# A change to a kernel

A Trainium2 kernel in Tile. Each change is traced through the code before it is run; then its result is given, and at the end why.

## The inputs

From the reference program:

~~~python
kernel_name = 'mk_gnn_ffn_d4_gnn_r8_32a928'
~~~

The reference program's inputs, by name, type and shape:

~~~text
x: float32 [256, 768]
src: int32 [4096]
dst: int32 [4096]
edge_type_3: int32 [4096]
L0_gnn_query_embs: float32 [8, 64, 768]
L0_gnn_W_rel1: float32 [3, 768, 768]
L0_gnn_W_root1: float32 [768, 768]
L0_gnn_b1: float32 [768]
L0_gnn_W_rel2: float32 [3, 768, 768]
L0_gnn_W_root2: float32 [768, 768]
L0_gnn_b2: float32 [768]
L0_gnn_Wg: float32 [768, 1536]
L0_gnn_bg: float32 [768]
L0_gnn_Wq: float32 [768, 1536]
L0_gnn_bq: float32 [768]
L0_ffn_g1: float32 [768]
L0_ffn_b1: float32 [768]
L0_ffn_g2: float32 [768]
L0_ffn_b2: float32 [768]
L0_ffn_Wr: float32 [768]
L0_ffn_br: float32 []
L0_ffn_Wq: float32 [768, 768]
L0_ffn_bq: float32 [768]
L0_ffn_Wk: float32 [768, 768]
L0_ffn_bk: float32 [768]
L0_ffn_Wv: float32 [768, 768]
L0_ffn_bv: float32 [768]
L0_ffn_Wo: float32 [768, 768]
L0_ffn_bo: float32 [768]
L0_ffn_Wm: float32 [768, 768]
L0_ffn_bm: float32 [768]
L0_ffn_W1: float32 [768, 384]
L0_ffn_bf1: float32 [384]
L0_ffn_W2: float32 [384, 768]
L0_ffn_bf2: float32 [768]
L1_gnn_W1: float32 [768, 1024]
L1_gnn_a_src1: float32 [4, 256]
L1_gnn_a_dst1: float32 [4, 256]
L1_gnn_b1: float32 [1024]
L1_gnn_g1: float32 [1024]
L1_gnn_be1: float32 [1024]
L1_gnn_Wr1: float32 [768, 1024]
L1_gnn_br1: float32 [1024]
L1_gnn_W2: float32 [1024, 768]
L1_gnn_a_src2: float32 [1, 768]
L1_gnn_a_dst2: float32 [1, 768]
L1_gnn_b2: float32 [768]
L1_gnn_g2: float32 [768]
L1_gnn_be2: float32 [768]
L1_gnn_Wr2: float32 [1024, 768]
L1_gnn_br2: float32 [768]
L1_ffn_Wr: float32 [8, 768]
L1_ffn_Wi: float32 [8, 384, 768]
L1_ffn_bi: float32 [8, 384]
L1_ffn_Wo: float32 [8, 768, 384]
L1_ffn_bo: float32 [8, 768]
L2_gnn_W1: float32 [1024, 768]
L2_gnn_att_src1: float32 [8, 128]
L2_gnn_att_dst1: float32 [8, 128]
L2_gnn_b1: float32 [1024]
L2_gnn_W2: float32 [768, 1024]
L2_gnn_att_src2: float32 [1, 768]
L2_gnn_att_dst2: float32 [1, 768]
L2_gnn_b2: float32 [768]
L2_ffn_gate_w: float32 [8, 768]
L2_ffn_gate_b: float32 [8]
L2_ffn_W1: float32 [8, 768, 768]
L2_ffn_B1: float32 [8, 768]
L2_ffn_W3: float32 [8, 768, 768]
L2_ffn_B3: float32 [8, 768]
L2_ffn_W2: float32 [8, 384, 768]
L2_ffn_B2: float32 [8, 768]
L2_ffn_Ws1: float32 [768, 768]
L2_ffn_Bs1: float32 [768]
L2_ffn_Ws3: float32 [768, 768]
L2_ffn_Bs3: float32 [768]
L2_ffn_Ws2: float32 [384, 768]
L2_ffn_Bs2: float32 [768]
L3_gnn_W: float32 [64, 64]
L3_gnn_attn_l: float32 [1, 12, 64]
L3_gnn_attn_r: float32 [1, 12, 64]
L3_gnn_W_res: float32 [64, 64]
L3_ffn_W_qkv: float32 [2304, 768]
L3_ffn_b_qkv: float32 [2304]
L3_ffn_W_gate: float32 [8, 768]
L3_ffn_b_gate: float32 [8]
L3_ffn_A: float32 [8, 16, 768]
L3_ffn_B_lora: float32 [8, 2304, 16]
L3_ffn_W_proj: float32 [768, 768]
L3_ffn_b_proj: float32 [768]
~~~

## The kernel

This version passes the check below. Parts that the changes do not touch are left out, as marked.

~~~python
from contextlib import ExitStack
import concourse.bass as bass
import concourse.tile as tile
from concourse import mybir
from concourse._compat import with_exitstack
from concourse.masks import make_identity
F32 = mybir.dt.float32
BF16 = mybir.dt.bfloat16
F16 = mybir.dt.float16
I32 = mybir.dt.int32
AF = mybir.ActivationFunctionType
OP = mybir.AluOpType
AX = mybir.AxisListType
P = 128
N = 256
NC = 2
D = 768
KD = D // P
NE = 4096
NREL = 3
NB, LQ = 8, 64
NPB = N // NB
EPS = 1e-5
BIG = 1e30
QSCALE = 0.125
COLS = [
# ... lines 27 to 32 left out
COL_AT = {}
NCOL = 0
# ... lines 35 to 37 left out
SMALL = [("L0_ffn_br", 1), ("L2_ffn_gate_b", 8), ("L3_ffn_b_gate", 8)]
SMALL_AT = {}
NSMALL = 0
# ... lines 41 to 44 left out
def graph_ffn_stack_kernel(ctx: ExitStack, tc: tile.TileContext, a: dict, out: bass.AP):
    nc = tc.nc
    const = ctx.enter_context(tc.tile_pool(name="const", bufs=1))
    small = ctx.enter_context(tc.tile_pool(name="small", bufs=3))
    wpool = ctx.enter_context(tc.tile_pool(name="weights", bufs=4))
    pools = {}
    def psum_pools(stack, banks, pairs):
        pools["ps"] = stack.enter_context(tc.tile_pool(name="psum", bufs=banks, space=bass.MemoryType.PSUM))
        pools["acc"] = stack.enter_context(tc.tile_pool(name="psacc", bufs=pairs, space=bass.MemoryType.PSUM))
    def bank(name="ps"):
        return pools["ps"].tile([P, 512], F32, tag="ps", name=name)
    def acc2(name="acc"):
        return pools["acc"].tile([P, 2, 512], F32, tag="acc", name=name)
    first_psum = ExitStack()
    psum_pools(first_psum, 2, 3)
    def st(shape, name, dtype=F32):
        return small.tile(shape, dtype, tag=name, name=name)
    def load_w(src, name):
        K, M = src.shape
        kc = K // P
        view = src.rearrange("(c p) n -> p c n", p=P)
        if kc * M <= KD * D:
            t = wpool.tile([P, kc, M], F32, tag="w", name=name)
            nc.sync.dma_start(t, view)
            return lambda k, lo, hi: t[:, k, lo:hi]
        if kc > KD:
            h = kc // 2
            ts = []
            for i in range(2):
                t = wpool.tile([P, h, M], F32, tag="w", name=f"{name}_{i}")
                nc.sync.dma_start(t, view[:, i * h:(i + 1) * h, :])
                ts.append(t)
            return lambda k, lo, hi: ts[k // h][:, k % h, lo:hi]
        h = M // 2
        ts = []
        for i in range(2):
            t = wpool.tile([P, kc, h], F32, tag="w", name=f"{name}_{i}")
            nc.sync.dma_start(t, view[:, :, i * h:(i + 1) * h])
            ts.append(t)
        return lambda k, lo, hi: ts[lo // h][:, k, lo - (lo // h) * h:hi - (lo // h) * h]
    def mm_t(ps, w, lo, xT, kcs, start=True, stop=True):
        for k in range(kcs):
            nc.tensor.matmul(ps, w(k, lo, lo + P), xT[:, k, :], start=start and k == 0, stop=stop and k == kcs - 1)
    def mm_n(acc, w, xT, kcs, c, m, stop=True):
        h = m // 2
        for i in range(2):
            for k in range(kcs):
                nc.tensor.matmul(acc[:, i, :h], xT[:, k, c * P:(c + 1) * P], w(k, i * h, (i + 1) * h),
                                 start=k == 0, stop=stop and k == kcs - 1)
    def halves(t):
        return t.rearrange("p (a n) -> p a n", a=2)
    x = const.tile([P, NC, D], F32, name="x")
    nc.sync.dma_start(x, a["x"].rearrange("(c p) d -> p c d", p=P))
    ids = const.tile([P, 3, NE // P], I32, name="ids")
    for i, n in enumerate(("src", "dst", "edge_type_3")):
        nc.sync.dma_start(ids[:, i, :], a[n].rearrange("(p c) -> p c", p=P))
    cols = const.tile([P, NCOL], F32, name="cols")
    nc.gpsimd.dma_start(cols, a["cols"])
    smalls = const.tile([P, NSMALL], F32, name="smalls")
    nc.gpsimd.dma_start(smalls, a["smalls"].partition_broadcast(P))
    def col(name, i):
        at = COL_AT[name] + i
        return cols[:, at:at + 1]
    qcols = const.tile([P, 2, KD], F32, name="qcols")
    for i, n in enumerate(("L0_ffn_bq", "L3_ffn_b_qkv")):
        nc.vector.tensor_scalar(qcols[:, i, :], cols[:, COL_AT[n]:COL_AT[n] + KD], QSCALE, None, op0=OP.mult)
    ident = const.tile([P, P], F32, name="ident")
    make_identity(nc, ident)
    ones = const.tile([P, P], F32, name="ones")
    nc.vector.memset(ones, 1.0)
    tri_i = const.tile([P, 8, 8], I32, name="tri_i")
    nc.gpsimd.iota(tri_i, pattern=[[1, 8], [-1, 8]], base=0, channel_multiplier=0)
    tri = const.tile([P, 8, 8], F32, name="tri")
    nc.vector.tensor_scalar(tri, tri_i, 0.0, None, op0=OP.is_gt)
    eps_t = const.tile([P, 1], F32, name="eps_t")
    nc.vector.memset(eps_t, EPS)
    def layernorm(src, dst, d, g=None, b=None):
        nch = 2
        w = d // nch
        stats = st([P, NC, nch, 6], "ln_stats")
        mv = st([P, NC, 2], "ln_mv")
        rs = st([P, NC], "ln_rs")
        for c in range(NC):
            for j in range(nch):
                nc.vector.bn_stats(stats[:, c, j, :], src[:, c, j * w:(j + 1) * w])
            nc.vector.bn_aggr(mv[:, c, :], stats[:, c, :, :])
        nc.scalar.activation(rs, mv[:, :, 1], AF.Sqrt, bias=eps_t)
        nc.vector.reciprocal(rs, rs)
        for c in range(NC):
            nc.vector.tensor_scalar(dst[:, c, :], src[:, c, :], mv[:, c, 0:1], rs[:, c:c + 1],
                                    op0=OP.subtract, op1=OP.mult)
            if g is not None:
                nc.vector.tensor_tensor(dst[:, c, :], dst[:, c, :], g, OP.mult)
                nc.vector.tensor_tensor(dst[:, c, :], dst[:, c, :], b, OP.add)
    def to_t(src, dst, kcs):
        for k in range(0, kcs, 2):
            ps = bank("ps_tr").rearrange("p (k n) -> p k n", k=2)
            for j in range(2):
                for c in range(NC):
                    nc.tensor.transpose(ps[:, j, c * P:(c + 1) * P], src[:, c, (k + j) * P:(k + j + 1) * P], ident)
            nc.scalar.copy(dst[:, k:k + 2, :], ps)
    def row_bcast(dst, col_of, n):
        for i in range(0, n, 2):
            w = min(2, n - i)
            ps = bank("ps_row").rearrange("p (k n) -> p k n", k=2)
            for j in range(w):
                for c in range(NC):
                    nc.tensor.matmul(ps[:, j, c * P:(c + 1) * P], col_of(c, i + j).to_broadcast([P, P]), ident,
                                     start=True, stop=True)
            nc.scalar.copy(dst[:, i:i + w, :], ps[:, :w, :])
# ... lines 155 to 168 left out
    def softmax8(v):
        m = st([P, NC], "sm_m")
        nc.vector.tensor_reduce(m, v, AX.X, OP.max)
        nc.vector.tensor_tensor(v, v, m[:, :, None].to_broadcast([P, NC, 8]), OP.subtract)
        nc.scalar.activation(v, v, AF.Exp)
    def normalize8(v):
        s = st([P, NC], "sm_s")
        nc.vector.tensor_reduce(s, v, AX.X, OP.add)
        nc.vector.reciprocal(s, s)
        nc.vector.tensor_tensor(v, v, s[:, :, None].to_broadcast([P, NC, 8]), OP.mult)
    def router(xT, wr):
        wrt = st([P, KD, 8], "router_w")
        nc.sync.dma_start(wrt, wr.rearrange("(c p) e -> p c e", p=P))
        ps = bank("ps_router")
        for c in range(NC):
            for k in range(KD):
                nc.tensor.matmul(ps[:, c * 8:(c + 1) * 8], xT[:, k, c * P:(c + 1) * P], wrt[:, k, :],
                                 start=k == 0, stop=k == KD - 1)
        lg = st([P, NC, 8], "router_l")
        nc.vector.tensor_copy(lg, ps[:, :16].rearrange("p (c e) -> p c e", c=NC))
        return lg
    def attention(pool, qT, kT, v, ctxT):
        def weigh(hp):
            acc = acc2("lg_acc")
            lg = acc.rearrange("p j (c n) -> p j c n", c=NC)
            for c in range(NC):
                for j in range(2):
                    r = slice(j * 64, (j + 1) * 64)
                    nc.tensor.matmul(lg[:, j, c, :], qT[r, hp, c * P:(c + 1) * P], kT[r, hp, :], start=True, stop=True)
            m = st([P, 2, NC], "at_m")
            nc.vector.tensor_reduce(m, lg, AX.X, OP.max, negate=True)
            pr = pool.tile([P, 2, NC, N], F32, tag="at_p", name="at_p", bufs=3)
            s = st([P, 2, NC], "at_s")
# ... lines 202 to 210 left out
        def mix(hp, pr):
            pt = pool.tile([P, 2, NC, N], F32, tag="at_pt", name="at_pt", bufs=2)
# ... lines 213 to 230 left out
    def gat(pool, xl, H, C, asrc, adst, cnt, neg, clamp, post):
        hc = H * C
        a2 = st([P, 2, NC, H], f"gat_a{H}")
        for w, row in enumerate((asrc, adst)):
            for c in range(NC):
                tmp = pool.tile([P, hc], F32, tag="gat_tmp", name="gat_tmp")
                nc.vector.tensor_tensor(tmp, xl[:, c, :], row, OP.mult)
                nc.vector.tensor_reduce(a2[:, w, c, :], tmp.rearrange("p (h c) -> p h c", h=H), AX.X, OP.add)
        arow = pool.tile([P, H, N], F32, tag="gat_row", name="gat_row", bufs=1)
        row_bcast(arow, lambda c, i: a2[:, 0, c, i:i + 1], H)
        for d in range(NC):
            z = pool.tile([P, H, N], F32, tag="gat_z", name="gat_z", bufs=2)
            e = pool.tile([P, H, N], F32, tag="gat_e", name="gat_e", bufs=1 if H > 8 else 2)
# ... lines 244 to 256 left out
            pt = pool.tile([P, H, NC, P], F32, tag="gat_z", name="gat_pt", bufs=2)
# ... lines 258 to 274 left out
    def scaled(dst, acc, rs, H, C):
        half = H * C // 2
        if H == 1:
            nc.vector.tensor_scalar(halves(dst), acc[:, :, :half], rs, None, op0=OP.mult)
            return
        h2 = H // 2
        for i in range(2):
            nc.vector.tensor_tensor(
                dst[:, i * half:(i + 1) * half].rearrange("p (h c) -> p h c", h=h2),
                acc[:, i, :half].rearrange("p (h c) -> p h c", h=h2),
                rs[:, i * h2:(i + 1) * h2, None].to_broadcast([P, h2, C]), OP.mult)
    rel_ctx = ExitStack()
    relT = rel_ctx.enter_context(tc.tile_pool(name="relp", bufs=1)).tile([P, NC, NREL, N], F32, name="relT")
    cnt = const.tile([P, NC, N], F32, name="cnt")
    pin = tc.keep_in_program_order
    with tc.tile_pool(name="g0", bufs=1) as g0, tc.tile_pool(name="g0t", bufs=3) as g0t, \
            tc.tile_pool(name="g0w", bufs=5) as g0w:
        def wtile(name, shape):
            n = shape[0] * shape[1]
            return g0w.tile([P, 2048], F32, tag="z", name=name)[:, :n].rearrange("p (a b) -> p a b", a=shape[0])
        xn = wtile("xn", (NC, D))
        layernorm(x, xn, D)
        hT = g0t.tile([P, KD, N], F32, tag="t", name="xT")
        to_t(xn, hT, KD)
        def z_of(w, hT, z, c):
            acc = acc2("z_acc")
            mm_n(acc, w, hT, KD, c, D)
            nc.scalar.copy(halves(z[:, c, :]), acc[:, :, :384])
        ws = [load_w(a["L0_gnn_W_rel1"][r], "w_rel") for r in range(NREL)]
        w_root = load_w(a["L0_gnn_W_root1"], "w_root")
        qT = g0.tile([P, KD, NB * LQ], F32, name="qT")
        nc.sync.dma_start(qT, a["L0_gnn_qT"].rearrange("(c p) n -> p c n", p=P))
        bg = g0.tile([P, KD], F32, name="bg")
        nc.sync.dma_start(bg, a["L0_gnn_bg"].rearrange("(c p) -> p c", p=P))
        zs0 = [wtile("z", (NC, D)) for _ in range(NREL)]
        pieces = [(r, c) for r in range(NREL) for c in range(NC)]
        with tc.tile_pool(name="graph", bufs=1) as gp, tc.tile_pool(name="onehot", bufs=5) as oh:
            iota_i = gp.tile([P, NREL * N], I32, name="iota_i")
            nc.gpsimd.iota(iota_i, pattern=[[1, NREL * N]], base=0, channel_multiplier=0)
            idf = gp.tile([P, 3, NE // P], F32, name="idf")
            nc.vector.tensor_copy(idf, ids)
            key = gp.tile([P, NE // P], F32, name="key")
            nc.vector.scalar_tensor_tensor(key, idf[:, 2, :], float(N), idf[:, 1, :], op0=OP.mult, op1=OP.add)
            iota_h = gp.tile([P, NREL * N], F16, name="iota_h")
# ... lines 319 to 321 left out
            for e in range(NE // P):
                src1 = oh.tile([P, N], BF16, name="src1")
                nc.vector.tensor_scalar(src1, iota_h[:, :N], idf[:, 0, e:e + 1], None, op0=OP.is_equal)
                key1 = oh.tile([P, NREL * N], BF16, name="key1")
# ... lines 326 to 330 left out
                if e % 8 == 7:
                    r, c = pieces.pop(0)
                    z_of(ws[r], hT, zs0[r], c)
            for s in range(NC):
                nc.vector.tensor_copy(halves(relT[:, s, :, :].rearrange("p r n -> p (r n)")), accs[s][:, :, :384])
            deg = acc2("deg")
# ... lines 337 to 341 left out
            allT = gp.tile([P, NC, N], F32, name="allT")
            nc.vector.tensor_tensor(allT, relT[:, :, 0, :], relT[:, :, 1, :], OP.add)
            nc.vector.tensor_tensor(allT, allT, relT[:, :, 2, :], OP.add)
            rdeg = gp.tile([P, NREL, N], F32, name="rdeg")
# ... lines 346 to 349 left out
            for r, c in pieces:
                z_of(ws[r], hT, zs0[r], c)
# ... lines 352 to 357 left out
        gt = gate_ctx.enter_context(tc.tile_pool(name="gate", bufs=1))
        ga = gt.tile([P, NB, D], BF16, name="ga")
        gb = gt.tile([P, 2, NB, D], BF16, name="gb")
        sela = gt.tile([P, 8, LQ], BF16, name="sela")
        selb = gt.tile([P, 2, 8, LQ], BF16, name="selb")
# ... lines 363 to 365 left out
        nodes = gt.tile([P, 16], F32, name="nodes")
# ... lines 367 to 371 left out
        def split3(ps, w, name):
            t = g0w.tile([P, 2048], F32, tag="z", name=name)
            rest = t[:, :w]
            parts = t[:, D:D + 3 * w // 2].bitcast(BF16).rearrange("p (s d) -> p s d", s=3)
            if w == D:
                first, r2 = halves(parts[:, 0, :]), halves(rest)
            else:
                first, r2 = parts[:, 0, :], rest
            nc.scalar.copy(first, ps)
            nc.vector.tensor_tensor(r2, ps, first, OP.subtract)
            nc.scalar.copy(parts[:, 1, :], rest)
            nc.vector.tensor_tensor(parts[:, 2, :], rest, parts[:, 1, :], OP.subtract)
            return parts
        def qg_steps(w, halves_of):
            for c, i in halves_of:
                fs = slice(i * 384, (i + 1) * 384)
                ps = bank("ps_qg")[:, :384]
                for k in range(KD):
                    pin(nc.tensor.matmul(ps, qT[:, k, c * P:(c + 1) * P], w(k, i * 384, (i + 1) * 384),
                                         start=k == 0, stop=k == KD - 1))
                    if k == KD - 1:
                        parts = split3(ps, 384, "qg")
                        for j in range(2):
                            b, r = c * 2 + j, slice(j * 64, (j + 1) * 64)
                            nc.sync.dma_start(ga[0:64, b, fs], parts[r, 0, :])
                            nc.sync.dma_start(ga[64:P, b, fs], parts[r, 1, :])
                            for u in range(2):
                                nc.sync.dma_start(gb[0:64, u, b, fs], parts[r, 2, :])
                    yield
        for layer in range(2):
            bias = ("L0_gnn_b1", "L0_gnn_b2")[layer]
            if layer == 0:
                zs, w = zs0, w_root
            else:
                zs = []
                for r in range(NREL):
                    w = load_w(a["L0_gnn_W_rel2"][r], "w_rel")
                    z = wtile("z", (NC, D))
                    for c in range(NC):
                        z_of(w, hT, z, c)
                    zs.append(z)
                w = load_w(a["L0_gnn_W_root2"], "w_root")
            gT = g0t.tile([P, KD, N], F32, tag="t", name="gT")
            for o in range(KD):
                ps = bank("ps_rgcn")[:, :N]
                mm_t(ps, w, o * P, hT, KD, stop=False)
# ... lines 418 to 422 left out
            hT = gT
            later = iter(())
            if layer == 0:
                w_gb = load_w(a["L0_gnn_WgBT"], "w_gb")
                todo = [(c, i) for c in range(NB // 2) for i in range(2)]
                for _ in qg_steps(w_gb, todo[:3]):
                    pass
                later = qg_steps(w_gb, todo[3:])
            w = load_w(a["L0_gnn_WgAT"], "w_ga")
            for c in range(NC):
                acc = acc2("hg_acc")
                mm_n(acc, w, hT, KD, c, D)
                parts = split3(acc[:, :, :384], D, "hg")
                for j in range(4):
                    for u in range(2):
                        for i in range(3):
                            n0 = j * NPB + u * 16
                            nc.sync.dma_start(gb[64 + i * 16:80 + i * 16, u, c * 4 + j, :], parts[n0:n0 + 16, i, :])
            qiT = g0t.tile([P, KD, N], F32, tag="t", name="qiT")
            q_ps = {}
            def form(b, f):
                fs = slice(f * P, (f + 1) * P)
                g = wtile("gate", (NPB, LQ))
                for u in range(2):
                    acc = acc2("gate_acc")
                    for i in range(2):
                        pin(nc.tensor.matmul(acc[:, i, :], ga[:, b, fs], sela, start=True, stop=False))
                        pin(nc.tensor.matmul(acc[:, i, :], gb[0:112, u, b, fs], selb[0:112, i], start=False, stop=True))
                    next(later, None)
                    pin(nc.scalar.activation(g[:, u * 16:(u + 1) * 16, :].rearrange("p n l -> p (n l)"),
                                             acc.rearrange("p a n -> p (a n)"), AF.Sigmoid, bias=bg[:, f:f + 1]))
                return g
            def total(b, f, g):
                pin(nc.vector.tensor_reduce(qiT[:, f, b * NPB:(b + 1) * NPB], g, AX.X, OP.add))
            units = [(b, f) for b in range(NB) for f in range(KD)]
            waiting = []
            for n, (b, f) in enumerate(units):
                if f == 0:
                    q_ps[b] = bank("ps_q")[:, :KD * LQ].rearrange("p (k l) -> p k l", k=KD)
                    nc.scalar.copy(q_ps[b], qT[:, :, b * LQ:(b + 1) * LQ])
                g = form(b, f)
                if n % 3 != 2:
                    q = qT[:, f, None, b * LQ:(b + 1) * LQ].to_broadcast([P, NPB, LQ])
                    pin(nc.gpsimd.tensor_tensor(g, g, q, OP.mult))
                    waiting.append((b, f, g))
                    continue
                late, waiting = waiting, []
                if n > 2:
                    total(*before)
                total(*late[0])
                pin(nc.vector.tensor_tensor(g, g, q_ps[b][:, f, None, :].to_broadcast([P, NPB, LQ]), OP.mult))
# ... lines 474 to 476 left out
            wa = load_w(a["L0_gnn_WqAT"], "w_qa")
            wb = load_w(a["L0_gnn_WqBT"], "w_qb")
            nT = g0t.tile([P, KD, N], F32, tag="t", name="nT")
            for o in range(KD):
                ps = bank("ps_alpha")[:, :N]
                mm_t(ps, wa, o * P, hT, KD, stop=False)
                mm_t(ps, wb, o * P, qiT, KD, start=False)
                two = wtile("two", (2, N))
                al, th = two[:, 0, :], two[:, 1, :]
                nc.scalar.activation(al, ps, AF.Sigmoid, bias=col("L0_gnn_bq", o))
                nc.scalar.activation(th, qiT[:, o, :], AF.Tanh)
                nc.vector.tensor_tensor(th, th, hT[:, o, :], OP.subtract)
                nc.vector.tensor_tensor(th, th, al, OP.mult)
                nc.vector.tensor_tensor(nT[:, o, :], th, hT[:, o, :], OP.add)
            hT = nT
        gate_ctx.close()
        for c in range(NC):
            acc = acc2("h_acc")
            for k in range(KD):
                nc.tensor.transpose(acc[:, k // 3, (k % 3) * P:(k % 3 + 1) * P], hT[:, k, c * P:(c + 1) * P], ident)
            nc.vector.tensor_tensor(halves(x[:, c, :]), acc[:, :, :384], halves(x[:, c, :]), OP.add)
    first_psum.close()
    psum_pools(ctx, 4, 2)
    rel_ctx.close()
    rows = ctx.enter_context(tc.tile_pool(name="rows", bufs=6))
    masks = ctx.enter_context(tc.tile_pool(name="masks", bufs=1))
    neg = masks.tile([P, NC, N], F32, name="neg")
    cnt1 = masks.tile([P, NC, N], F32, name="cnt1")
    neg1 = masks.tile([P, NC, N], F32, name="neg1")
    def row(name):
        src = a[name]
        t = rows.tile([P, 1024], F32, tag="row", name="row")[:, :src.shape[0]]
        nc.gpsimd.dma_start(t, src.partition_broadcast(P))
        return t
    with tc.tile_pool(name="f0", bufs=4) as f0, tc.tile_pool(name="f0t", bufs=5) as f0t, \
            tc.tile_pool(name="f0a", bufs=3) as f0a:
        def nat(name):
            return f0.tile([P, NC, D], F32, tag="nat", name=name)
        def tr(name):
            return f0t.tile([P, KD, N], F32, tag="t", name=name)
# ... lines 517 to 520 left out
        nT = tr("nT")
        to_t(nrm, nT, KD)
        before = f0a.tile([P, NC, N], F32, name="before", bufs=1)
        for c in range(NC):
            bi = f0a.tile([P, N], I32, name="before_i", bufs=2)
            nc.gpsimd.iota(bi, pattern=[[1, N]], base=-c * P, channel_multiplier=-1)
            nc.vector.tensor_scalar(before[:, c, :], bi, 0.0, None, op0=OP.is_lt)
        ps = bank("ps_score")[:, :N]
        for k in range(KD):
            nc.tensor.matmul(ps, col("L0_ffn_Wr", k).to_broadcast([P, P]), nT[:, k, :], start=k == 0, stop=k == KD - 1)
        sc = f0a.tile([P, N], F32, name="sc", bufs=1)
        at = SMALL_AT["L0_ffn_br"]
        nc.scalar.activation(sc, ps, AF.Sigmoid, bias=smalls[:, at:at + 1])
        own = f0a.tile([P, NC], F32, name="own", bufs=1)
        mask = f0a.tile([P, NC], F32, name="mask", bufs=1)
        keep = f0a.tile([P, NC], F32, name="keep", bufs=1)
        wcol = f0a.tile([P, NC], F32, name="wcol", bufs=1)
        for c in range(NC):
            t1 = f0a.tile([P, N], F32, name="t1", bufs=2)
            t2 = f0a.tile([P, N], F32, name="t2", bufs=2)
# ... lines 541 to 554 left out
        ps = bank("ps_pool")
# ... lines 556 to 559 left out
        pooled = f0a.tile([P, KD], F32, name="pooled", bufs=1)
# ... lines 561 to 623 left out
    with tc.tile_pool(name="g1", bufs=1) as g1, tc.tile_pool(name="g1a", bufs=2) as g1a:
        hc = 1024
        xn = g1.tile([P, NC, D], F32, name="xn1")
        layernorm(x, xn, D)
        h0T = g1.tile([P, KD, N], F32, name="h0T")
        to_t(xn, h0T, KD)
        w = load_w(a["L1_gnn_W1"], "w_g1")
        xl = g1.tile([P, NC, hc], F32, name="xl1")
# ... lines 632 to 635 left out
        h1 = g1.tile([P, NC, hc], F32, name="h1")
        asrc, adst, b1 = row("L1_gnn_a_src1"), row("L1_gnn_a_dst1"), row("L1_gnn_b1")
        def post(d, acc, rs):
            scaled(h1[:, d, :], acc, rs, 4, 256)
            nc.vector.tensor_tensor(h1[:, d, :], h1[:, d, :], b1, OP.add)
# ... lines 641 to 649 left out
        h1T = g1.tile([P, 8, N], F32, name="h1T")
        to_t(h1, h1T, 8)
        w = load_w(a["L1_gnn_W2"], "w_g2")
        xl2 = g1.tile([P, NC, D], F32, name="xl2")
# ... lines 654 to 657 left out
        h2 = g1.tile([P, NC, D], F32, name="h2")
        asrc, adst, b2 = row("L1_gnn_a_src2"), row("L1_gnn_a_dst2"), row("L1_gnn_b2")
        def post(d, acc, rs):
            scaled(h2[:, d, :], acc, rs, 1, D)
            nc.vector.tensor_tensor(h2[:, d, :], h2[:, d, :], b2, OP.add)
# ... lines 663 to 672 left out
    def add_acc(accs):
        for c in range(NC):
            nc.vector.tensor_tensor(halves(x[:, c, :]), accs[c][:, :, :384], halves(x[:, c, :]), OP.add)
    def weights_t(pool, cw, n, name):
        cwT = pool.tile([n, N], F32, name=name)
        nc.vector.memset(cwT, 1.0)
        ps = bank("ps_cw")
        for c in range(NC):
            nc.tensor.transpose(ps[:8, c * P:(c + 1) * P], cw[:, c, :], ident)
        nc.vector.tensor_copy(cwT[:8, :], ps[:8, :N])
        return cwT
    def down(accs, gT, w, first):
        for c in range(NC):
            for i in range(2):
                for k in range(3):
                    nc.tensor.matmul(accs[c][:, i, :384], gT[:, k, c * P:(c + 1) * P],
                                     w(k, i * 384, (i + 1) * 384), start=first and k == 0, stop=False)
    def down_bias(accs, cwT, b):
        for c in range(NC):
            for i in range(2):
                nc.tensor.matmul(accs[c][:, i, :384], cwT[:, c * P:(c + 1) * P], b[:, i * 384:(i + 1) * 384],
                                 start=False, stop=True)
    with tc.tile_pool(name="f1", bufs=1) as f1, tc.tile_pool(name="f1a", bufs=3) as f1a:
        xn = f1.tile([P, NC, D], F32, name="xn2")
        layernorm(x, xn, D)
        xT = f1.tile([P, KD, N], F32, name="xT2")
        to_t(xn, xT, KD)
        bo = f1.tile([8, D], F32, name="bo1")
# ... lines 701 to 706 left out
        wrow = f1.tile([P, 8, N], F32, name="wrow1")
# ... lines 708 to 710 left out
        for e in range(8):
            wi = load_w(a["L1_ffn_WiT"][e], "w_i")
            wo = load_w(a["L1_ffn_WoT"][e], "w_o")
            gT = f1a.tile([P, 3, N], F32, name="gT1")
# ... lines 715 to 722 left out
    with tc.tile_pool(name="g2", bufs=1) as g2, tc.tile_pool(name="g2a", bufs=2) as g2a:
        hc = 1024
        xn = g2.tile([P, NC, D], F32, tag="n", name="xn3")
        layernorm(x, xn, D)
        xT = g2.tile([P, 8, N], F32, tag="t", name="xT3")[:, :KD, :]
        to_t(xn, xT, KD)
        w = load_w(a["L2_gnn_W1T"], "w_g3")
        xl = g2.tile([P, NC, hc], F32, tag="l", name="xl3")
# ... lines 731 to 734 left out
        h1 = g2.tile([P, NC, hc], F32, name="h3")
        asrc, adst, b1 = row("L2_gnn_att_src1"), row("L2_gnn_att_dst1"), row("L2_gnn_b1")
        def post(d, acc, rs):
            scaled(h1[:, d, :], acc, rs, 8, 128)
            nc.vector.tensor_tensor(h1[:, d, :], h1[:, d, :], b1, OP.add)
            nc.vector.tensor_scalar(h1[:, d, :], h1[:, d, :], 0.0, None, op0=OP.max)
        gat(g2a, xl, 8, 128, asrc, adst, cnt, neg, OP.add, post)
        h1T = g2.tile([P, 8, N], F32, tag="t", name="h3T")
        to_t(h1, h1T, 8)
        w = load_w(a["L2_gnn_W2T"], "w_g4")
        xl2 = g2.tile([P, NC, D], F32, tag="n", name="xl4")
# ... lines 746 to 749 left out
        h2 = g2.tile([P, NC, hc], F32, tag="l", name="h4")[:, :, :D]
        asrc, adst, b2 = row("L2_gnn_att_src2"), row("L2_gnn_att_dst2"), row("L2_gnn_b2")
        def post(d, acc, rs):
            scaled(h2[:, d, :], acc, rs, 1, D)
            nc.vector.tensor_tensor(h2[:, d, :], h2[:, d, :], b2, OP.add)
            nc.vector.tensor_tensor(x[:, d, :], x[:, d, :], h2[:, d, :], OP.add)
        gat(g2a, xl2, 1, D, asrc, adst, cnt, neg, OP.add, post)
    with tc.tile_pool(name="f2", bufs=1) as f2, tc.tile_pool(name="f2a", bufs=3) as f2a:
        xn = f2.tile([P, NC, D], F32, name="xn4")
        layernorm(x, xn, D)
        xT = f2.tile([P, KD, N], F32, name="xT4")
        to_t(xn, xT, KD)
        b2 = f2.tile([9, D], F32, name="b2")
# ... lines 763 to 767 left out
        at = SMALL_AT["L2_ffn_gate_b"]
        s8 = st([P, NC, 8], "s8")
        nc.vector.tensor_tensor(s8, cw, smalls[:, None, at:at + 8].to_broadcast([P, NC, 8]), OP.add)
        sg = st([P, NC, 4], "sg")
# ... lines 772 to 780 left out
        wrow = f2.tile([P, 8, N], F32, name="wrow2")
# ... lines 782 to 784 left out
        for e in range(9):
# ... lines 786 to 792 left out
            gT = f2a.tile([P, 3, N], F32, name="gT2")
            for o in range(3):
# ... lines 795 to 798 left out
                h = f2a.tile([P, 2, N], F32, name="hsw")
# ... lines 800 to 806 left out
                sgm = f2a.tile([P, N], F32, name="sgm")
# ... lines 808 to 815 left out
    with tc.tile_pool(name="g3", bufs=1) as g3, tc.tile_pool(name="g3a", bufs=2) as g3a:
        xn = g3.tile([P, NC, D], F32, tag="n", name="xn5")
        layernorm(x, xn, D)
        xT = g3.tile([P, KD, N], F32, name="xT5")
        to_t(xn, xT, KD)
        bd = g3.tile([P, 2, P], F32, name="bd")
# ... lines 822 to 825 left out
        ft = g3.tile([P, NC, D], F32, name="ft")
        res = g3.tile([P, NC, D], F32, name="res")
# ... lines 828 to 834 left out
        h = g3.tile([P, NC, D], F32, tag="n", name="h5")
        def post(d, acc, rs):
            scaled(h[:, d, :], acc, rs, 12, 64)
            nc.vector.tensor_tensor(h[:, d, :], h[:, d, :], res[:, d, :], OP.add)
            nc.vector.scalar_tensor_tensor(x[:, d, :], h[:, d, :], 0.0, x[:, d, :], op0=OP.max, op1=OP.add)
        gat(g3a, ft, 12, 64, row("L3_gnn_attn_l"), row("L3_gnn_attn_r"), cnt, neg, OP.max, post)
    with tc.tile_pool(name="f3", bufs=1) as f3, tc.tile_pool(name="f3a", bufs=3) as f3a:
        xn = f3.tile([P, NC, D], F32, name="xn6")
        layernorm(x, xn, D)
        xT = f3.tile([P, KD, N], F32, name="xT6")
        to_t(xn, xT, KD)
        wa = load_w(a["L3_ffn_AT"], "w_a")
        bl = f3.tile([P, 3 * D], F32, name="bl")
        nc.sync.dma_start(bl, a["L3_ffn_BT"])
        cw = router(xT, a["L3_ffn_W_gateT"])
        at = SMALL_AT["L3_ffn_b_gate"]
# ... lines 851 to 856 left out
        ad = f3.tile([P, NC, P], F32, name="ad")
        ps = bank("ps_ad").rearrange("p (c n) -> p c n", c=4)
# ... lines 859 to 865 left out
        adT = f3.tile([P, N], F32, name="adT")
        ps = bank("ps_adT")[:, :N]
# ... lines 868 to 870 left out
        aT = f3.tile([P, KD, N], F32, name="aT6")
        kT = f3.tile([P, KD, N], F32, name="kT6")
# ... lines 873 to 883 left out
        v = f3.tile([P, NC, D], F32, name="v6")
# ... lines 885 to 895 left out
        cT = f3.tile([P, KD, N], F32, name="cT6")
# ... lines 897 to 908 left out
    def split(w, axis):
        return np.concatenate([np.take(w, range(0, w.shape[axis], 2), axis), np.take(w, range(1, w.shape[axis], 2), axis)], axis)
# ... lines 911 to 949 left out
def kernel(**inputs):
# ... lines 951 to 954 left out
    for name, v in _laid_out(inputs).items():
        arrays[f"in_{name}"] = v
        args[name] = nc.dram_tensor(f"in_{name}", v.shape, mybir.dt.from_np(v.dtype), kind="ExternalInput").ap()
    out = nc.dram_tensor("out_0", (N, D), F32, kind="ExternalOutput").ap()
# ... lines 959 to 963 left out
~~~

## The check

Each version is built for the chip and then run in the instruction-level simulator with its race detector on. The run must end, and the outputs must be finite and agree with the reference within bounds. A version can fail by a data race, a semaphore race, a deadlock, NaN or inf, wrong values, a read of memory that it has not written, or a refusal by the build. The simulator fills memory that was never written with NaN and refuses most reads of bytes that still belong to an earlier tile. Tile gives a tile its slot at its first write; tiles of one tag take their slots in the order in which the code first writes them, while other ready work may be reordered; a deadlock over slots is found when the kernel is built. The race detector takes semaphore waits and drains, with what follows from them, as order. Queue order serves between TensorE's matmuls and transposes, except in the row-tile case below; on another engine it does not order a compute instruction's write after an earlier compute instruction's read, whatever the distance. It also counts as data races, when nothing orders them, two engines on one PSUM bank and 32-partition quadrant, reads included; two matmuls from different row tiles of one tiling mode into one bank and quadrant; and two Pool instructions in which different Q7 cores both read or both write the same 16 partitions, the cores being counted from each operand's start partition. A wait on an engine's compute instruction covers its earlier compute instructions. Most reads of SBUF or PSUM bytes last written under another tensor's name are refused, padding included.

## Change 1, to the kernel above

~~~diff
--- before.py
+++ after.py
@@ -45,20 +45,20 @@
 def graph_ffn_stack_kernel(ctx: ExitStack, tc: tile.TileContext, a: dict, out: bass.AP):
     nc = tc.nc
     const = ctx.enter_context(tc.tile_pool(name="const", bufs=1))
-    small = ctx.enter_context(tc.tile_pool(name="small", bufs=3))
+    small = ctx.enter_context(tc.tile_pool(name="small", bufs=2))
     wpool = ctx.enter_context(tc.tile_pool(name="weights", bufs=4))
-    pools = {}
-    def psum_pools(stack, banks, pairs):
-        pools["ps"] = stack.enter_context(tc.tile_pool(name="psum", bufs=banks, space=bass.MemoryType.PSUM))
-        pools["acc"] = stack.enter_context(tc.tile_pool(name="psacc", bufs=pairs, space=bass.MemoryType.PSUM))
+    psum = ctx.enter_context(tc.tile_pool(name="psum", bufs=1, space=bass.MemoryType.PSUM))
+    psacc = ctx.enter_context(tc.tile_pool(name="psacc", bufs=2, space=bass.MemoryType.PSUM))
+    turn = [0]
+    def one_bank(tag, name):
+        return psum.tile([P, 512], F32, tag=tag, name=name, bufs=2 if tag == "al" else 1)
     def bank(name="ps"):
-        return pools["ps"].tile([P, 512], F32, tag="ps", name=name)
+        turn[0] += 1
+        return one_bank(("al", "sd", "al", "qy")[turn[0] % 4], name)
     def acc2(name="acc"):
-        return pools["acc"].tile([P, 2, 512], F32, tag="acc", name=name)
-    first_psum = ExitStack()
-    psum_pools(first_psum, 2, 3)
-    def st(shape, name, dtype=F32):
-        return small.tile(shape, dtype, tag=name, name=name)
+        return psacc.tile([P, 2, 512], F32, tag="acc", name=name)
+    def st(shape, name, dtype=F32, bufs=2):
+        return small.tile(shape, dtype, tag=name, name=name, bufs=bufs)
     def load_w(src, name):
         K, M = src.shape
         kc = K // P
@@ -110,8 +110,6 @@
         nc.vector.tensor_scalar(qcols[:, i, :], cols[:, COL_AT[n]:COL_AT[n] + KD], QSCALE, None, op0=OP.mult)
     ident = const.tile([P, P], F32, name="ident")
     make_identity(nc, ident)
-    ones = const.tile([P, P], F32, name="ones")
-    nc.vector.memset(ones, 1.0)
     tri_i = const.tile([P, 8, 8], I32, name="tri_i")
     nc.gpsimd.iota(tri_i, pattern=[[1, 8], [-1, 8]], base=0, channel_multiplier=0)
     tri = const.tile([P, 8, 8], F32, name="tri")
@@ -195,10 +193,10 @@
                 for j in range(2):
                     r = slice(j * 64, (j + 1) * 64)
                     nc.tensor.matmul(lg[:, j, c, :], qT[r, hp, c * P:(c + 1) * P], kT[r, hp, :], start=True, stop=True)
-            m = st([P, 2, NC], "at_m")
+            m = st([P, 2, NC], "at_m", bufs=3)
             nc.vector.tensor_reduce(m, lg, AX.X, OP.max, negate=True)
             pr = pool.tile([P, 2, NC, N], F32, tag="at_p", name="at_p", bufs=3)
-            s = st([P, 2, NC], "at_s")
+            s = st([P, 2, NC], "at_s", bufs=3)
             for j in range(2):
                 for c in range(NC):
                     nc.scalar.activation(pr[:, j, c, :], lg[:, j, c, :], AF.Exp, bias=m[:, j, c:c + 1],
@@ -287,27 +285,34 @@
     relT = rel_ctx.enter_context(tc.tile_pool(name="relp", bufs=1)).tile([P, NC, NREL, N], F32, name="relT")
     cnt = const.tile([P, NC, N], F32, name="cnt")
     pin = tc.keep_in_program_order
-    with tc.tile_pool(name="g0", bufs=1) as g0, tc.tile_pool(name="g0t", bufs=3) as g0t, \
-            tc.tile_pool(name="g0w", bufs=5) as g0w:
+    dram = rel_ctx.enter_context(tc.tile_pool(name="dram", bufs=2, space=bass.MemoryType.DRAM))
+    with tc.tile_pool(name="g0", bufs=1) as g0, tc.tile_pool(name="g0t", bufs=2) as g0t, \
+            tc.tile_pool(name="g0s", bufs=2) as g0s, tc.tile_pool(name="g0w", bufs=5) as g0w:
         def wtile(name, shape):
             n = shape[0] * shape[1]
             return g0w.tile([P, 2048], F32, tag="z", name=name)[:, :n].rearrange("p (a b) -> p a b", a=shape[0])
+        def feature_tile(name):
+            return g0t.tile([P, KD, N], F32, tag="t", name=name)
         xn = wtile("xn", (NC, D))
         layernorm(x, xn, D)
-        hT = g0t.tile([P, KD, N], F32, tag="t", name="xT")
+        hT = feature_tile("xT")
         to_t(xn, hT, KD)
-        def z_of(w, hT, z, c):
-            acc = acc2("z_acc")
-            mm_n(acc, w, hT, KD, c, D)
-            nc.scalar.copy(halves(z[:, c, :]), acc[:, :, :384])
+        def z_of(w, hT, z, c, i):
+            ps = bank("ps_z")[:, :384]
+            for k in range(KD):
+                nc.tensor.matmul(ps, hT[:, k, c * P:(c + 1) * P], w(k, i * 384, (i + 1) * 384),
+                                 start=k == 0, stop=k == KD - 1)
+            nc.scalar.copy(z[:, c, i * 384:(i + 1) * 384], ps)
         ws = [load_w(a["L0_gnn_W_rel1"][r], "w_rel") for r in range(NREL)]
         w_root = load_w(a["L0_gnn_W_root1"], "w_root")
         qT = g0.tile([P, KD, NB * LQ], F32, name="qT")
         nc.sync.dma_start(qT, a["L0_gnn_qT"].rearrange("(c p) n -> p c n", p=P))
         bg = g0.tile([P, KD], F32, name="bg")
         nc.sync.dma_start(bg, a["L0_gnn_bg"].rearrange("(c p) -> p c", p=P))
-        zs0 = [wtile("z", (NC, D)) for _ in range(NREL)]
-        pieces = [(r, c) for r in range(NREL) for c in range(NC)]
+        w_gb = load_w(a["L0_gnn_WgBT"], "w_gb")
+        w_ga = load_w(a["L0_gnn_WgAT"], "w_ga")
+        zs = [wtile("z", (NC, D)) for _ in range(NREL)]
+        pieces = [(r, c, i) for r in range(NREL) for c in range(NC) for i in range(2)]
         with tc.tile_pool(name="graph", bufs=1) as gp, tc.tile_pool(name="onehot", bufs=5) as oh:
             iota_i = gp.tile([P, NREL * N], I32, name="iota_i")
             nc.gpsimd.iota(iota_i, pattern=[[1, NREL * N]], base=0, channel_multiplier=0)
@@ -328,11 +333,13 @@
                     for i in range(2):
                         nc.tensor.matmul(accs[s][:, i, :384], src1[:, s * P:(s + 1) * P], key1[:, i * 384:(i + 1) * 384],
                                          start=e == 0, stop=e == last)
-                if e % 8 == 7:
-                    r, c = pieces.pop(0)
-                    z_of(ws[r], hT, zs0[r], c)
+                if e % 4 == 3:
+                    r, c, i = pieces.pop(0)
+                    z_of(ws[r], hT, zs[r], c, i)
             for s in range(NC):
                 nc.vector.tensor_copy(halves(relT[:, s, :, :].rearrange("p r n -> p (r n)")), accs[s][:, :, :384])
+            ones = gp.tile([P, P], F32, name="ones")
+            nc.vector.memset(ones, 1.0)
             deg = acc2("deg")
             for i in range(2):
                 for s in range(NC):
@@ -347,8 +354,8 @@
             nc.vector.reciprocal(rdeg, rdeg)
             for s in range(NC):
                 nc.vector.tensor_tensor(relT[:, s, :, :], relT[:, s, :, :], rdeg, OP.mult)
-            for r, c in pieces:
-                z_of(ws[r], hT, zs0[r], c)
+            for r, c, i in pieces:
+                z_of(ws[r], hT, zs[r], c, i)
             ps = bank("ps_cnt").rearrange("p (d n) -> p d n", d=NC)
             for d in range(NC):
                 for s in range(NC):
@@ -369,78 +376,135 @@
         for i in range(2):
             nc.vector.tensor_copy(selb[0:64, i], ident[0:64, None, 0:64].to_broadcast([64, 8, LQ]))
             nc.vector.tensor_copy(selb[64:P, i], nodes[64:P, i * 8:(i + 1) * 8, None].to_broadcast([64, 8, LQ]))
-        def split3(ps, w, name):
-            t = g0w.tile([P, 2048], F32, tag="z", name=name)
-            rest = t[:, :w]
-            parts = t[:, D:D + 3 * w // 2].bitcast(BF16).rearrange("p (s d) -> p s d", s=3)
-            if w == D:
-                first, r2 = halves(parts[:, 0, :]), halves(rest)
-            else:
-                first, r2 = parts[:, 0, :], rest
-            nc.scalar.copy(first, ps)
-            nc.vector.tensor_tensor(r2, ps, first, OP.subtract)
-            nc.scalar.copy(parts[:, 1, :], rest)
-            nc.vector.tensor_tensor(parts[:, 2, :], rest, parts[:, 1, :], OP.subtract)
+        def split3(ps, name):
+            t = g0s.tile([P, 576], F32, tag="stg", name=name)
+            parts = t.bitcast(BF16).rearrange("p (s d) -> p s d", s=3)
+            nc.scalar.copy(parts[:, 0, :], ps)
+            nc.vector.tensor_tensor(ps, ps, parts[:, 0, :], OP.subtract)
+            nc.scalar.copy(parts[:, 1, :], ps)
+            nc.vector.tensor_tensor(parts[:, 2, :], ps, parts[:, 1, :], OP.subtract)
             return parts
-        def qg_steps(w, halves_of):
-            for c, i in halves_of:
-                fs = slice(i * 384, (i + 1) * 384)
-                ps = bank("ps_qg")[:, :384]
+        def q_terms(w, c, i):
+            fs = slice(i * 384, (i + 1) * 384)
+            ps = one_bank("sd", "ps_qg")[:, :384]
+            for k in range(KD):
+                pin(nc.tensor.matmul(ps, qT[:, k, c * P:(c + 1) * P], w(k, i * 384, (i + 1) * 384),
+                                     start=k == 0, stop=k == KD - 1))
+                if k < KD - 1:
+                    yield
+            parts = split3(ps, "qg")
+            for j in range(2):
+                b, r = c * 2 + j, slice(j * 64, (j + 1) * 64)
+                nc.sync.dma_start(ga[0:64, b, fs], parts[r, 0, :])
+                nc.sync.dma_start(ga[64:P, b, fs], parts[r, 1, :])
+                for u in range(2):
+                    nc.sync.dma_start(gb[0:64, u, b, fs], parts[r, 2, :])
+            yield
+        def node_terms(w, hT, c, i):
+            fs = slice(i * 384, (i + 1) * 384)
+            ps = one_bank("sd", "ps_hg")[:, :384]
+            for k in range(KD):
+                pin(nc.tensor.matmul(ps, hT[:, k, c * P:(c + 1) * P], w(k, i * 384, (i + 1) * 384),
+                                     start=k == 0, stop=k == KD - 1))
+                if k < KD - 1:
+                    yield
+            parts = split3(ps, "hg")
+            rows = dram.tile([P, 3, 384], BF16, tag="rows", name="hg_rows")
+            nc.sync.dma_start(rows, parts)
+            j0 = 0
+            if c == 0:
+                j0 = 1
+                for u in range(2):
+                    for s in range(3):
+                        nc.sync.dma_start(gb[64 + s * 16:80 + s * 16, u, 0, fs], parts[u * 16:(u + 1) * 16, s, :])
+            v = rows.rearrange("(j u n) s d -> u s n j d", j=4, u=2)
+            for u in range(2):
+                for s in range(3):
+                    nc.sync.dma_start(gb[64 + s * 16:80 + s * 16, u, c * 4 + j0:(c + 1) * 4, fs], v[u, s][:, j0:, :])
+            yield
+        al_ps = {}
+        def alpha_nodes(w, hT, c):
+            al_ps[c] = [one_bank("al", "ps_alpha")[:, :384] for _ in range(2)]
+            for i in range(2):
                 for k in range(KD):
-                    pin(nc.tensor.matmul(ps, qT[:, k, c * P:(c + 1) * P], w(k, i * 384, (i + 1) * 384),
-                                         start=k == 0, stop=k == KD - 1))
-                    if k == KD - 1:
-                        parts = split3(ps, 384, "qg")
-                        for j in range(2):
-                            b, r = c * 2 + j, slice(j * 64, (j + 1) * 64)
-                            nc.sync.dma_start(ga[0:64, b, fs], parts[r, 0, :])
-                            nc.sync.dma_start(ga[64:P, b, fs], parts[r, 1, :])
-                            for u in range(2):
-                                nc.sync.dma_start(gb[0:64, u, b, fs], parts[r, 2, :])
+                    pin(nc.tensor.matmul(al_ps[c][i], hT[:, k, c * P:(c + 1) * P], w(k, i * 384, (i + 1) * 384),
+                                         start=k == 0, stop=False))
                     yield
+        summed = set()
+        def alpha_gates(w, qiT, c):
+            for f in range(KD):
+                while not all((b, f) in summed for b in range(c * 4, c * 4 + 4)):
+                    yield
+                for i in range(2):
+                    pin(nc.tensor.matmul(al_ps[c][i], qiT[:, f, c * P:(c + 1) * P], w(f, i * 384, (i + 1) * 384),
+                                         start=False, stop=f == KD - 1))
+                    yield
+        def blend(hT, qiT, nT, qy, c):
+            cs = slice(c * P, (c + 1) * P)
+            als = []
+            for t in range(2):
+                als.append(g0s.tile([P, 576], F32, tag="stg", name="al")[:, :384])
+                nc.scalar.copy(als[t], al_ps[c][t])
+            for t in range(2):
+                ks = slice(t * 3, t * 3 + 3)
+                sg = one_bank("sd", "ps_blend")[:, :384].rearrange("p (k n) -> p k n", k=3)
+                for k in range(3):
+                    pin(nc.tensor.transpose(sg[:, k, :], als[t][:, k * P:(k + 1) * P], ident))
+                th = qy[:, P:].rearrange("p (k n) -> p k n", k=3)
+                nc.scalar.activation(th, qiT[:, ks, cs], AF.Tanh)
+                nc.vector.tensor_tensor(nT[:, ks, cs], th, hT[:, ks, cs], OP.subtract)
+                for k in range(3):
+                    nc.scalar.activation(sg[:, k, :], sg[:, k, :], AF.Sigmoid, bias=col("L0_gnn_bq", t * 3 + k))
+                nc.vector.tensor_tensor(th, sg, nT[:, ks, cs], OP.mult)
+                nc.vector.tensor_tensor(nT[:, ks, cs], th, hT[:, ks, cs], OP.add)
+                yield
+        def residual(hT, c):
+            for t in range(2):
+                ps = one_bank("sd", "ps_h")[:, :384]
+                for k in range(3):
+                    pin(nc.tensor.transpose(ps[:, k * P:(k + 1) * P], hT[:, t * 3 + k, c * P:(c + 1) * P], ident))
+                xs = x[:, c, t * 384:(t + 1) * 384]
+                nc.vector.tensor_tensor(xs, ps, xs, OP.add)
+                yield
+        def run(*gens):
+            for g in gens:
+                for _ in g:
+                    pass
+        def chained(*gens):
+            for g in gens:
+                yield from g
         for layer in range(2):
             bias = ("L0_gnn_b1", "L0_gnn_b2")[layer]
             if layer == 0:
-                zs, w = zs0, w_root
-            else:
-                zs = []
-                for r in range(NREL):
-                    w = load_w(a["L0_gnn_W_rel2"][r], "w_rel")
-                    z = wtile("z", (NC, D))
-                    for c in range(NC):
-                        z_of(w, hT, z, c)
-                    zs.append(z)
-                w = load_w(a["L0_gnn_W_root2"], "w_root")
-            gT = g0t.tile([P, KD, N], F32, tag="t", name="gT")
+                run(q_terms(w_gb, 0, 0), q_terms(w_gb, 0, 1))
+            gT = feature_tile("gT")
             for o in range(KD):
                 ps = bank("ps_rgcn")[:, :N]
-                mm_t(ps, w, o * P, hT, KD, stop=False)
+                mm_t(ps, w_root, o * P, hT, KD, stop=False)
                 for r in range(NREL):
                     for s in range(NC):
                         nc.tensor.matmul(ps, zs[r][:, s, o * P:(o + 1) * P], relT[:, s, r, :],
                                          start=False, stop=r == NREL - 1 and s == NC - 1)
                 nc.scalar.activation(gT[:, o, :], ps, AF.Relu, bias=col(bias, o))
-            hT = gT
-            later = iter(())
+            run(node_terms(w_ga, gT, 0, 0), node_terms(w_ga, gT, 0, 1))
+            wa = load_w(a["L0_gnn_WqAT"], "w_qa")
+            wb = load_w(a["L0_gnn_WqBT"], "w_qb")
+            qiT = g0.tile([P, KD, N], F32, tag="qiT", name="qiT")
+            nT = feature_tile("nT")
+            qy = one_bank("qy", "ps_qy")
             if layer == 0:
-                w_gb = load_w(a["L0_gnn_WgBT"], "w_gb")
-                todo = [(c, i) for c in range(NB // 2) for i in range(2)]
-                for _ in qg_steps(w_gb, todo[:3]):
-                    pass
-                later = qg_steps(w_gb, todo[3:])
-            w = load_w(a["L0_gnn_WgAT"], "w_ga")
-            for c in range(NC):
-                acc = acc2("hg_acc")
-                mm_n(acc, w, hT, KD, c, D)
-                parts = split3(acc[:, :, :384], D, "hg")
-                for j in range(4):
-                    for u in range(2):
-                        for i in range(3):
-                            n0 = j * NPB + u * 16
-                            nc.sync.dma_start(gb[64 + i * 16:80 + i * 16, u, c * 4 + j, :], parts[n0:n0 + 16, i, :])
-            qiT = g0t.tile([P, KD, N], F32, tag="t", name="qiT")
-            q_ps = {}
-            def form(b, f):
+                ws = [load_w(a["L0_gnn_W_rel2"][r], "w_rel") for r in range(NREL)]
+                first = chained(q_terms(w_gb, 1, 0), q_terms(w_gb, 1, 1), node_terms(w_ga, gT, 1, 0),
+                                q_terms(w_gb, 2, 0), q_terms(w_gb, 3, 0), node_terms(w_ga, gT, 1, 1),
+                                q_terms(w_gb, 2, 1), q_terms(w_gb, 3, 1))
+                second = chained(alpha_nodes(wa, gT, 0), alpha_gates(wb, qiT, 0),
+                                 blend(gT, qiT, nT, qy, 0), alpha_nodes(wa, gT, 1),
+                                 alpha_gates(wb, qiT, 1))
+            else:
+                first = chained(node_terms(w_ga, gT, 1, 0), node_terms(w_ga, gT, 1, 1), alpha_nodes(wa, gT, 0))
+                second = chained(alpha_gates(wb, qiT, 0), blend(gT, qiT, nT, qy, 0), residual(nT, 0),
+                                 alpha_nodes(wa, gT, 1), alpha_gates(wb, qiT, 1))
+            def form(b, f, side):
                 fs = slice(f * P, (f + 1) * P)
                 g = wtile("gate", (NPB, LQ))
                 for u in range(2):
@@ -448,55 +512,50 @@
                     for i in range(2):
                         pin(nc.tensor.matmul(acc[:, i, :], ga[:, b, fs], sela, start=True, stop=False))
                         pin(nc.tensor.matmul(acc[:, i, :], gb[0:112, u, b, fs], selb[0:112, i], start=False, stop=True))
-                    next(later, None)
+                    next(side, None)
                     pin(nc.scalar.activation(g[:, u * 16:(u + 1) * 16, :].rearrange("p n l -> p (n l)"),
                                              acc.rearrange("p a n -> p (a n)"), AF.Sigmoid, bias=bg[:, f:f + 1]))
                 return g
             def total(b, f, g):
                 pin(nc.vector.tensor_reduce(qiT[:, f, b * NPB:(b + 1) * NPB], g, AX.X, OP.add))
-            units = [(b, f) for b in range(NB) for f in range(KD)]
-            waiting = []
-            for n, (b, f) in enumerate(units):
-                if f == 0:
-                    q_ps[b] = bank("ps_q")[:, :KD * LQ].rearrange("p (k l) -> p k l", k=KD)
-                    nc.scalar.copy(q_ps[b], qT[:, :, b * LQ:(b + 1) * LQ])
-                g = form(b, f)
+                summed.add((b, f))
+            summed.clear()
+            half = NB // 2
+            units = [(b, f, first) for b in range(half) for f in range(KD)]
+            units += [(b, f, second) for f in range(KD) for b in range(half, NB)]
+            waiting, before = [], None
+            for n, (b, f, side) in enumerate(units):
+                q = qT[:, f, b * LQ:(b + 1) * LQ]
+                if n % 3 == 2:
+                    at = (n // 3) % 2 * LQ
+                    q_ps = qy[:, at:at + LQ]
+                    nc.scalar.copy(q_ps, q)
+                g = form(b, f, side)
                 if n % 3 != 2:
-                    q = qT[:, f, None, b * LQ:(b + 1) * LQ].to_broadcast([P, NPB, LQ])
-                    pin(nc.gpsimd.tensor_tensor(g, g, q, OP.mult))
+                    pin(nc.gpsimd.tensor_tensor(g, g, q[:, None, :].to_broadcast([P, NPB, LQ]), OP.mult))
                     waiting.append((b, f, g))
                     continue
                 late, waiting = waiting, []
-                if n > 2:
+                if before is not None:
                     total(*before)
                 total(*late[0])
-                pin(nc.vector.tensor_tensor(g, g, q_ps[b][:, f, None, :].to_broadcast([P, NPB, LQ]), OP.mult))
+                pin(nc.vector.tensor_tensor(g, g, q_ps[:, None, :].to_broadcast([P, NPB, LQ]), OP.mult))
                 total(b, f, g)
                 before = late[1]
             total(*before)
-            wa = load_w(a["L0_gnn_WqAT"], "w_qa")
-            wb = load_w(a["L0_gnn_WqBT"], "w_qb")
-            nT = g0t.tile([P, KD, N], F32, tag="t", name="nT")
-            for o in range(KD):
-                ps = bank("ps_alpha")[:, :N]
-                mm_t(ps, wa, o * P, hT, KD, stop=False)
-                mm_t(ps, wb, o * P, qiT, KD, start=False)
-                two = wtile("two", (2, N))
-                al, th = two[:, 0, :], two[:, 1, :]
-                nc.scalar.activation(al, ps, AF.Sigmoid, bias=col("L0_gnn_bq", o))
-                nc.scalar.activation(th, qiT[:, o, :], AF.Tanh)
-                nc.vector.tensor_tensor(th, th, hT[:, o, :], OP.subtract)
-                nc.vector.tensor_tensor(th, th, al, OP.mult)
-                nc.vector.tensor_tensor(nT[:, o, :], th, hT[:, o, :], OP.add)
+            run(second, blend(gT, qiT, nT, qy, 1))
             hT = nT
+            if layer == 0:
+                w_root = load_w(a["L0_gnn_W_root2"], "w_root")
+                w_ga = load_w(a["L0_gnn_WgAT"], "w_ga")
+                zs = [wtile("z", (NC, D)) for _ in range(NREL)]
+                for c in range(NC):
+                    for r in range(NREL):
+                        for i in range(2):
+                            z_of(ws[r], hT, zs[r], c, i)
+            else:
+                run(residual(hT, 1))
         gate_ctx.close()
-        for c in range(NC):
-            acc = acc2("h_acc")
-            for k in range(KD):
-                nc.tensor.transpose(acc[:, k // 3, (k % 3) * P:(k % 3 + 1) * P], hT[:, k, c * P:(c + 1) * P], ident)
-            nc.vector.tensor_tensor(halves(x[:, c, :]), acc[:, :, :384], halves(x[:, c, :]), OP.add)
-    first_psum.close()
-    psum_pools(ctx, 4, 2)
     rel_ctx.close()
     rows = ctx.enter_context(tc.tile_pool(name="rows", bufs=6))
     masks = ctx.enter_context(tc.tile_pool(name="masks", bufs=1))
~~~

### Trace

1. The diff in order.
   - Pools: `small` goes 3→2 bufs. PSUM becomes tags `al` (2), `sd` (1), `qy` (1) and `acc` (2 pairs). `bank()` rotates over `al`, `sd` and `qy`.
   - `ones` moves from `const` into `gp`. `at_m` and `at_s` keep 3 bufs.
   - `g0t` goes 3→2, `g0s` and a DRAM pool are new, and `z_of` works on one bank per half.
   - `w_gb` and `w_ga` load early, and the 12 pieces go one per 4 edge chunks.
   - `split3` works in PSUM. New generators: `q_terms`, `node_terms`, `alpha_nodes`, `alpha_gates`, `blend`, `residual`.
   - `units` gets a new order. `qy` holds q copies and the tanh. The layer 2 `z_of` moves to the end of layer 0, the closing residual into generators.

2. PSUM space. 2+1+1 banks plus 2 pairs of 2 is 8, the whole of PSUM per partition. `first_psum` and its second pool pair are gone, so nothing else allocates there. It fits exactly.

3. Are three pairs needed anywhere? In the edge loop `accs[0]` and `accs[1]` hold both pairs. `z_of` formerly took the third and now takes `bank("ps_z")[:, :384]`, 1536 bytes of one bank. `deg = acc2("deg")` comes after the copies that read `accs`, so a pair is released. Pieces: `e % 4 == 3` fires 8 times over 32 trips, 4 of 12 remain for the loop after, and every (r, c, i) is covered.

4. Weight slots, 4 of them. Could a load wait for ever? rel 0, 1, 2 and root take 0 to 3. `w_gb` takes slot 0 after `z_of` with r=0, and `w_ga` takes slot 1 after r=1. Then `wa` follows rel 2 and `wb` follows root, which the RGCN reads earlier in the code. The three rel2 loads are written before the last reads of `w_gb`, `w_ga` and `wa`. Nothing in those reads needs rel2 data; its first reader is the closing `z_of`. The `ga` and `gb` DMAs on the same queue are ready while the rel2 loads lack a slot, and ready work may pass them. Next in the tag come `w_root` (after `wb`) and `w_ga` (after `ws[0]`), then layer 1's `wa` and `wb`. There is no cycle.

5. Do the generators deliver before their readers? `first` has 24 units with two `next` calls each, 48. Each `q_terms` or `node_terms` yields 5+1=6, and eight of them give 48, so the last body finishes at call 48. Unit (0,0) needs block 0 and unit (1,0) block 1, both run beforehand. Unit (2,0) is n=12, after 24 calls; `q_terms(1,*)` ended at 12. Unit (4,0) is n=24, after 48 calls; q terms 2 and 3 and nodes c=1 are in. In layer 1 the node terms for c=1 end at call 12, well before block 4, and `ga` and `gb[0:64]` keep layer 0's q terms.

6. `gb[0:112]`: is each row written? Rows 0–63 come from `parts[r, 2, :]`, rows 64–111 from three groups of 16. For c=0, j=0, the source is `parts[u*16:(u+1)*16, s, :]`. The rest comes from `v[u, s][:, j0:, :]`, shape [16, 3, 384], against `gb[..., 1:4, fs]`, the same shape. "(j u n)" with j=4, u=2 gives n=16 and row j*32+u*16+n, equal to the old `n0`. For c=1 it is [16, 4, 384] on blocks 4–7. The DRAM tile is wholly written by a DMA first. The Trainium skill, on DMA, says that queue order does not order such a read, so the completion wait is required; Tile derives it from the accesses to that tile.

7. `alpha_gates` spins in `while not all(...)`. Can `run(second, ...)` loop without end? `total` runs for `late[0]`, the current unit and the previous `late[1]`. n=47 is 2 mod 3, and `total(*before)` ends the list, so all 48 pairs are in `summed` before `run`. Inside `next` a miss merely yields. Since `summed.add` follows the reduction, each matmul comes after the reduction that writes its columns. Layer 0's `second` has 12+12+2+12+12=50 steps or more against 48, and the remainder is run out. Layer 1's has 40 plus misses.

8. Accumulation flags. `al_ps[c][0]` and `[1]` are separate banks, `start` is at k=0 only, and the gate matmuls use `start=False` and stop at f=5. Other matmuls in between hit `sd` or `acc`. Does another `al` tile intrude? `bank()` is not called between `alpha_nodes` and `blend`. For c=1 both banks are taken after `blend` c=0 copied them out. The skill's PSUM page says that a first_mm clears only its own bank in the quadrants written, so these groups do not disturb each other.

9. Vector and Scalar operands in PSUM. `tensor_tensor(ps, ps, parts...)` has one PSUM input and an fp32 output. `tensor_tensor(th, sg, nT...)` has `sg` in PSUM and `nT` in SBUF. `th` minus `hT` also has one. The Sigmoid runs in place on `sg`. The limit of one PSUM tensor input holds each time.

10. The `qy` bank: q copies use columns 0–63 and 64–127, `th` uses 128–511. Could ACT and DVE meet in this bank? Both address one tile, and Tile serialises a same-bank pair of two engines within a tensor. Copy, multiply, tanh and subtract all lie in program order, which gives no cycle with the pins.

11. Blend layout. `al` is node × feature; the transpose of block k gives features t*3+k by nodes of c, matching `col("L0_gnn_bq", t * 3 + k)` and `hT[:, ks, cs]`. The result is (tanh−h)·sigmoid+h as before. `residual` transposes `nT` after both halves of c are written; layer 0 makes none, and layer 1 covers c=0 and c=1 once each.

12. SBUF slots. Tag `t` has two: xT, gT, then nT after the RGCN frees xT; the next gT follows the blend, and the next nT follows layer 1's RGCN. `qiT` is single and freed by the last tanh. `stg` has two and `blend` holds both with no other request inside. Tag `z` holds at most `before`, two waiting and the current one, 4 of 5. Layer 2's `zs` are first written r=0, 1, 2 at c=0, their tile order.

13. SBUF bytes in the gate phase: const without `cols` 9720; weights 73728; relT 6144; g0 18456; g0t 12288; g0s 4608; g0w 40960; gate tiles printed 40000. The sum is 205904 against about 208 KiB, leaving about 6,900. `cols` is some hundreds of bytes, and the `small` tags at 2 bufs look like 5–6 KiB. Growth is 4608 less 512 for `ones`, less a third of `small`. This looks to fit, though some of lines 363 to 371 are unseen.

14. Later stages. `bank()` cycles four banks where four existed, but a long-held bank now blocks its tag; printed users evacuate at once. attention, gat, weigh, mix and rank_mask are partly left out, and so is any later use of `ones`; no printed line reads it after `gp` closes.

15. Weighing. No fault was found in the printed lines. The riskiest new access is the `gb` fill through the DRAM `rows` tile, closed by `nc.sync.dma_start(rows, parts)` covering it whole with matching row arithmetic. Residual risks are SBUF room, then a slot cycle in unseen code. The forecast is that the version will pass.

Verdict before the run: it passes the check (chance of passing: 79 in 100).

### Result

The version passed the check. It also gave the right result on a Trainium2 chip.

## Why change 1 passed

A near version read memory that it had not written, or went out of bounds:

~~~text
RuntimeError: Attempt to read data for sbuf tensor qiT_755 (id: 116) accessed memory that's partially uninitialized
~~~

From that version to this one:

~~~diff
--- before.py
+++ after.py
@@ -431,6 +431,9 @@
                                          start=k == 0, stop=False))
                     yield
-        def alpha_gates(w, qiT, c, fs):
-            for f in fs:
+        summed = set()
+        def alpha_gates(w, qiT, c):
+            for f in range(KD):
+                while not all((b, f) in summed for b in range(c * 4, c * 4 + 4)):
+                    yield
                 for i in range(2):
                     pin(nc.tensor.matmul(al_ps[c][i], qiT[:, f, c * P:(c + 1) * P], w(f, i * 384, (i + 1) * 384),
@@ -495,11 +498,11 @@
                                 q_terms(w_gb, 2, 0), q_terms(w_gb, 3, 0), node_terms(w_ga, gT, 1, 1),
                                 q_terms(w_gb, 2, 1), q_terms(w_gb, 3, 1))
-                second = chained(alpha_nodes(wa, gT, 0), alpha_gates(wb, qiT, 0, range(KD)),
+                second = chained(alpha_nodes(wa, gT, 0), alpha_gates(wb, qiT, 0),
                                  blend(gT, qiT, nT, qy, 0), alpha_nodes(wa, gT, 1),
-                                 alpha_gates(wb, qiT, 1, range(KD - 1)))
+                                 alpha_gates(wb, qiT, 1))
             else:
                 first = chained(node_terms(w_ga, gT, 1, 0), node_terms(w_ga, gT, 1, 1), alpha_nodes(wa, gT, 0))
-                second = chained(alpha_gates(wb, qiT, 0, range(KD)), blend(gT, qiT, nT, qy, 0), residual(nT, 0),
-                                 alpha_nodes(wa, gT, 1), alpha_gates(wb, qiT, 1, range(KD - 1)))
+                second = chained(alpha_gates(wb, qiT, 0), blend(gT, qiT, nT, qy, 0), residual(nT, 0),
+                                 alpha_nodes(wa, gT, 1), alpha_gates(wb, qiT, 1))
             def form(b, f, side):
                 fs = slice(f * P, (f + 1) * P)
@@ -516,4 +519,6 @@
             def total(b, f, g):
                 pin(nc.vector.tensor_reduce(qiT[:, f, b * NPB:(b + 1) * NPB], g, AX.X, OP.add))
+                summed.add((b, f))
+            summed.clear()
             half = NB // 2
             units = [(b, f, first) for b in range(half) for f in range(KD)]
@@ -539,5 +544,5 @@
                 before = late[1]
             total(*before)
-            run(second, alpha_gates(wb, qiT, 1, [KD - 1]), blend(gT, qiT, nT, qy, 1))
+            run(second, blend(gT, qiT, nT, qy, 1))
             hT = nT
             if layer == 0:
~~~

The delicate place is `second`: `alpha_gates` reads `qiT` inside `next(side, None)`, while `total` writes those columns up to four units late. `while not all((b, f) in summed ...)` holds the matmul back until `total` has traced every needed `tensor_reduce`. The matmul then follows that write in the code, and Tile makes it wait.

The near version counted calls instead. In layer 0, 12+12+2+12 = 38 steps precede the gates for c=1, so f=4 falls on calls 47 and 48 of the second half, inside `form` for n=47. Unit n=43 is (7, 4). It is the `late[1]` of its group, so its `total` comes only after that `form` returns. The matmul is pinned and reads `qiT[:, 4, P:2 * P]` with the last 32 columns unwritten, which fits "partially uninitialized" on `qiT_755`. Layer 1 has the same fault earlier: f=3 is reached at n=41, before the totals of n=37 and n=39. The message names the tensor but not the matmul; the layer 0 read is the likely one.

The rule comes from the code and the message: a read traced before its write gets no dependency on that write. In the passing version those calls merely yield, and `run(second, ...)` finishes the gates after `total(*before)`.

The trace in hindsight. Step 7 decided it: it tied each gate matmul to `summed.add` after the reduction and showed that the spin ends, since all 48 pairs are present before `run`. It did not work out which call would otherwise come too early (n=47 in layer 0, n=41 in layer 1).

The counts recomputed agree: 48 `first` steps, 50 and 40 `second` steps, 205904 bytes.

Step 13 guessed the sizes of `cols` and `small`, with lines unseen; step 14 rested on left-out attention and gat code; step 4 relied on ready DMAs passing the rel2 loads. The pass settles that space sufficed and that no slot cycle arose.

To carry over. When a generator's work is interleaved with a loop that writes its operands late, work out for each step whether the write has already been traced, and look for a guard on the data itself rather than on a count of calls.
